# A change to a kernel

A Trainium2 kernel in raw Bass. Each change is traced through the code before it is run; then its result is given, and at the end why.

## The inputs

From the reference program:

~~~python
kernel_name = 'mk_decoder_preln_d1_seqx_r8_3be545'
~~~

The reference program's inputs, by name, type and shape:

~~~text
x: float32 [4, 256, 256]
itok_BxS_13_99985: int32 [4, 256]
ctx_2048: float32 [4, 256, 256]
L0_attn_W_attn: float32 [256, 768]
L0_attn_W_proj: float32 [256, 256]
L0_attn_lambda_q1: float32 [256]
L0_attn_lambda_k1: float32 [256]
L0_attn_lambda_q2: float32 [256]
L0_attn_lambda_k2: float32 [256]
L0_ffn_router_w: float32 [256, 8]
L0_ffn_w1: float32 [8, 256, 1024]
L0_ffn_w2: float32 [8, 512, 256]
L0_ffn_w_gate: float32 [256, 1024]
L0_ffn_w_up: float32 [256, 1024]
L0_ffn_w_down: float32 [1024, 256]
~~~

## The kernel

This version passes the check below. Parts that the changes do not touch are left out, as marked.

~~~python
from contextlib import ExitStack
import numpy as np
import concourse.bass as bass
from concourse import mybir
F32 = mybir.dt.float32
F32R = mybir.dt.float32r
BF16 = mybir.dt.bfloat16
I32 = mybir.dt.int32
U32 = mybir.dt.uint32
ALU = mybir.AluOpType
ACT = mybir.ActivationFunctionType
AXX = mybir.AxisListType.X
P = 128
B, S, D = 4, 256, 256
T = B * S
TT = T // P
TB = S // P
HALF = T // 2
TH = HALF // P
KD = D // P
H = 16
HD = D // H
HP = 32
Q4 = 4
NQ = H // Q4
LAMBDA_INIT = 0.2
SCALE = float(HD // 2) ** -0.5
EPS = 1e-5
Q_PARTS = (0, 0, 1, 0, 2, 1)
K_PARTS = (0, 1, 0, 2, 0, 1)
NT = len(Q_PARTS)
PIECES = (((0, S), (S, HALF)), ((HALF, T),))
KS_ROWS = NT * HD
KA_ROWS = KS_ROWS + 3
XE = 4
VOCAB = 12500
PER_X = VOCAB // XE
E = 8
INTER = 512
SHARED = 1024
NM = (T * 2 + E * (P - 1)) // P
MAGIC = float(0x5F3759DF)
HEADS_IN_SLOT = (2, 2, 1, 1, 2, 1, 1, 1)
HEADS_AT_END = (3, 2)
SBUF_FROM, SBUF_TO = 16512, 229344
HIGH_LAG, LOW_LAG = 2, 3
WARM_UP = 3
def decoder_layer(nc, x, ids, ctxT, w_qk, w_v, w_proj, lam_vecs, router_w, w1, w2, w_gate, w_up, w_down,
                  ident_c, coef_c, iota_c, before_c, tiles_c, out):
    with ExitStack() as ctx:
        places, free = {}, [SBUF_FROM]
        def sb(name, shape, dt=F32, over=None):
            if over is None:
                places[name] = free[0]
                free[0] += -(-int(np.prod(shape[1:])) * mybir.dt.size(dt) // 32) * 32
                assert free[0] <= SBUF_TO
            else:
                places[name] = places[over[0]] + 4 * over[1]
            return nc.alloc_sbuf_tensor_at(name, shape, dt, offset=places[name], align_bytes=32)
        def sem(name):
            return ctx.enter_context(nc.semaphore(name))
        xs = sb("xs", [P, TT, D])
        hn = sb("hn", [P, TT, D])
        hT = sb("hT", [P, KD, T])
# ... lines 65 to 67 left out
        pre = sb("pre", [P, 6144])
# ... lines 69 to 74 left out
        wsg = pre[:, 0:4096].rearrange("p (o k f) -> p o k f", o=2, k=KD)
# ... lines 76 to 99 left out
        ct = sb("ct", [P, XE, KD, D])
        moe = sb("moe", [P, 3584])
        xmask = moe[:, 0:2048].bitcast(BF16).rearrange("p (e t) -> p e t", e=XE)
        xt = moe[:, 0:512].rearrange("p (s d) -> p s d", s=2)
        xtT = moe[:, 512:1024].rearrange("p (s t) -> p s t", s=2)
        ma = moe[:, 1024:2048].rearrange("p (s f) -> p s f", s=2)
        maT = moe[:, 2048:3072].rearrange("p (s f) -> p s f", s=2)
        ysb = moe[:, 3072:3584].rearrange("p (s d) -> p s d", s=2)
        idb = moe[:, 2048:3072].bitcast(I32)
        hTh = sb("hTh", [P, KD, T], F32R, over=("hT", 0))
        hTl = sb("hTl", [P, KD, T], F32R, over=("early", 0))
        cth = sb("cth", [P, XE, KD, D], F32R, over=("mid", 0))
        ctl = sb("ctl", [P, XE, KD, D], F32R, over=("mid", 2048))
        aTh = sb("aTh", [P, XE * KD, HALF], F32R, over=("big", W2O))
        aTl = sb("aTl", [P, XE * KD, HALF], F32R, over=("big", W2O + 4096))
        am = ct[:, :, :, :].rearrange("p e k d -> p (e k d)").rearrange("p (s t) -> p s t", s=4)
        zrow = sb("zrow", [P, D])
        before = sb("before", [P, P])
        beforeb = sb("beforeb", [P, P], BF16)
        onesb = sb("onesb", [P, P], BF16)
        tiles = sb("tiles", [1, NM, E - 1])
        tge = sb("tge", [1, NM, E - 1])
        eidf = sb("eidf", [1, NM])
        eid = sb("eid", [1, NM], I32)
        chosen = sb("chosen", [P, TT, E], BF16)
        cnt = sb("cnt", [P, 6, E])
        posf = sb("posf", [P, TT, E])
        posm = sb("posm", [P, 2, TT, E])
        posr = sb("posr", [P, 2, TT])
        pos = sb("pos", [P, 2 * TT], U32)
        aT = mid[:, 0:4096].rearrange("p (f t) -> p f t", f=8)
        sg = mid[:, 4096:5120].rearrange("p (s t) -> p s t", s=2)
        pm = mid[:, 5120:6144].rearrange("p (s t) -> p s t", s=2)
        msg = pm
        rw = sb("rw", [P, KD, E])
        iota = sb("iota", [P, E])
        lg = sb("lg", [P, TT, E])
        mx8 = sb("mx8", [P, TT, 8])
        ix8 = sb("ix8", [P, TT, 8], U32)
        ixf = sb("ixf", [P, TT, 2])
        oh = sb("oh", [P, 2, TT, E])
        gw = sb("gw", [P, 4, TT])
        w1v = big[:, 0:W2O].rearrange("p (e k f) -> p e k f", e=E, k=KD)
        w2v = big[:, W2O:W2O + E * W2S].rearrange("p (e k n) -> p e k n", e=E, k=INTER // P)
        gat = big[:, 0:2 * TT * D].rearrange("p (r t d) -> p r t d", r=2, t=TT)
        ps_s = [ctx.enter_context(nc.psum_tensor(f"ps_s{i}", [P, 512], F32)) for i in range(2)]
        ps_t = [ctx.enter_context(nc.psum_tensor(f"ps_t{i}", [P, 1024], F32)) for i in range(2)]
        ps_o = ctx.enter_context(nc.psum_tensor("ps_o", [P, 512], F32))
        ps_m = ctx.enter_context(nc.psum_tensor("ps_m", [P, 512], F32))
        FIRST_S = (ps_s[0], ps_s[1], ps_o)
        qk_dram = nc.dram_tensor("qk_parts", (2, 3, KD, P, T), BF16, kind="Internal").ap()
        xp_dram = nc.dram_tensor("routed_rows", (NM * P, D), F32, kind="Internal").ap()
        yp_dram = nc.dram_tensor("routed_out", (NM * P, D), F32, kind="Internal").ap()
        mx_dram = nc.dram_tensor("mx_parts", (3, TB, H, P), BF16, kind="Internal").ap()
# ... lines 154 to 161 left out
        ld_rw = sem("ld_rw")
# ... lines 163 to 170 left out
        hT_sb = sem("hT_sb")
# ... lines 172 to 199 left out
        pool_step = sem("pool_step")
        xp_ps = sem("xp_ps")
        xp_sg = sem("xp_sg")
        xp_pm = sem("xp_pm")
        xa_ok = sem("xa_ok")
        xh_ok = sem("xh_ok")
        xl_ok = sem("xl_ok")
        hl_ok = sem("hl_ok")
        cs_ok = sem("cs_ok")
        xy_ps = sem("xy_ps")
        x2_ok = sem("x2_ok")
        lg_ps = sem("lg_ps")
        lg_sb = sem("lg_sb")
        gd_ok = sem("gd_ok")
        ge_ok = sem("ge_ok")
        ch_ok = sem("ch_ok")
        rk_ps = sem("rk_ps")
        pos_ok = sem("pos_ok")
        eid_ok = sem("eid_ok")
        lt_ok = sem("lt_ok")
        ld_lt = sem("ld_lt")
        ld_ws = sem("ld_ws")
        ld_we = sem("ld_we")
        zr_ok = sem("zr_ok")
# ... lines 224 to 227 left out
        ga_ok = sem("ga_ok")
        gy_ps = sem("gy_ps")
# ... lines 230 to 247 left out
        FS, FB = SHARED // P, INTER // P
        block = ctx.enter_context(nc.Block())
        class Steps:
            def __init__(self, eng, s):
                self.eng, self.s, self.n, self.off = eng, s, 0, None
            def done(self, ins):
                self.n += 1
                ins.then_inc(self.s, 1)
            def wait(self):
                self.eng.wait_ge(self.s, self.n if self.off is None else self.off + self.n)
        @block.sync
        def _(sp):
# ... lines 260 to 267 left out
            sp.dma_start(idb, ids.partition_broadcast(P)).then_inc(ld_ids, 16)
            sp.dma_start(rw[:], router_w.rearrange("(k p) e -> p k e", p=P)).then_inc(ld_rw, 16)
            for hf in range(2):
                tok = slice(hf * HALF, (hf + 1) * HALF)
                for w in range(2):
                    sp.wait_ge(qk_h, 4 * hf + 2 * w + 2)
                    sp.wait_ge(qk_l, 4 * hf + 2 * w + 2)
                    for j in range(3):
                        sp.dma_start(qk_dram[w, j, :, :, tok].rearrange("b p t -> p b t"),
                                     parts[:, w, j, :, tok]).then_inc(qk_out[w], 16)
                for piece, (t0, t1) in enumerate(PIECES[hf]):
                    for dst, w, of in ((qst, 0, Q_PARTS), (kst, 1, K_PARTS)):
# ... lines 280 to 284 left out
            def aug(b):
                sp.wait_ge(nm_ready, b + 1)
                sp.dma_start(mx_dram.rearrange("j t h n -> (t h) j n"), nmp[:, :, :]).then_inc(aug_out, 16)
                sp.wait_ge(aug_out, 16 * b + 16)
                for tt in range(TB):
                    sp.dma_start(qst[KS_ROWS:KA_ROWS, :, bass.ds(b * S + tt * P, P)],
                                 mx_dram[:, tt, :, :]).then_inc(aug_in, 16)
            for b in range(B):
                if b > 0:
                    sp.wait_ge(aug_in, 32 * b)
                aug(b)
                if b == 1:
                    sp.dma_start(ct[:], ctxT).then_inc(ld_ct, 16)
                    sp.wait_ge(zr_ok, 1)
                    sp.dma_start(xp_dram.rearrange("(n p) d -> p n d", p=P),
# ... lines 300 to 302 left out
            for o, w in enumerate((w_gate, w_up)):
                sp.dma_start(wsg[:, o, :, :], w.rearrange("(k p) f -> p k f", p=P)).then_inc(ld_ws, 16)
            sp.dma_start(wsd, w_down.rearrange("(k p) n -> p k n", p=P)).then_inc(ld_ws, 16)
            for e in range(E):
                sp.dma_start(w1v[:, e, :, :], w1[e].rearrange("(k p) f -> p k f", p=P)).then_inc(ld_we, 16)
# ... lines 308 to 310 left out
            def load_rows(i, par):
                sp.wait_ge(xT_ps, i + 1)
                sp.dma_start(xt[:, par, :], xp_dram[bass.ds(i * P, P), :]).then_inc(ld_xt[par], 16)
# ... lines 314 to 323 left out
        def _(pool):
# ... lines 325 to 339 left out
            for e in range(1, XE):
# ... lines 341 to 346 left out
                pool.wait_ge(pool_step, steps)
                pool.tensor_tensor(xmask[:, e - 1, :], xge[:, a, :], xge[:, c, :], ALU.subtract).then_inc(pool_step, 1)
                steps += 1
                pool.wait_ge(pool_step, steps)
                if e == XE - 1:
                    pool.tensor_copy(xmask[:, e, :], xge[:, c, :]).then_inc(mask_ok, 1)
            def vcopy(b, src):
                pool.wait_ge(pv_done, 8 * b + 2)
                pool.tensor_copy(vaug[:, :, :, 0:HD], src).then_inc(vaug_ok, 1)
            pool.wait_ge(v_sb, 4)
            pool.wait_ge(s_const, 2)
            vcopy(0, vall[:, 0:TB, :, :])
            pool.wait_ge(ld_ct, 16)
            pool.wait_ge(qk_out[0], 96)
            pool.wait_ge(qk_out[1], 96)
            pool.tensor_copy(cth[:, :, :, :], ct[:]).then_inc(cs_ok, 1)
            pool.wait_ge(cs_ok, 1)
            pool.tensor_tensor(ctl[:, :, :, :], ct[:], cth[:, :, :, :].bitcast(F32), ALU.subtract).then_inc(cs_ok, 1)
            with pool.Fori(1, B) as b:
                vcopy(b, vall[:, bass.ds(b * TB, TB), :, :])
            pool.wait_ge(mask_ok, 1)
            pool.wait_ge(cs_ok, 2)
            for n in range(2 * XE * KD):
                hf, e, fb = n // 8, (n % 8) // 2, n % 2
                pool.wait_ge(xp_pm, n + 1)
                if n >= 4:
                    pool.wait_ge(xh_ok, n - 3)
                    pool.wait_ge(xl_ok, n - 3)
                pool.tensor_tensor(am[:, n % 4, :], pm[:, n % 2, :], xmask[:, e, hf * HALF:(hf + 1) * HALF],
                                   ALU.mult).then_inc(xa_ok, 1)
            pool.wait_ge(pos_ok, 1)
            pool.wait_ge(zr_out, 16)
            for t in range(TT):
                for r in range(2):
                    pool.indirect_dma_start(out=xp_dram[:, :],
                                            out_offset=bass.IndirectOffsetOnAxis(ap=pos[:, r * TT + t:r * TT + t + 1], axis=0),
                                            in_=hn[:, t, :], in_offset=None).then_inc(scat, 16)
            def store_rows(i, par):
                pool.wait_ge(my_sb, i + 3)
                pool.dma_start(yp_dram[bass.ds(i * P, P), :], ysb[:, par, :]).then_inc(y_out[par], 16)
# ... lines 387 to 398 left out
        def _(act):
            act.dma_start(ident[:], ident_c).then_inc(ld_ident, 16)
            act.dma_start(wqk[:], w_qk).then_inc(ld_wqk, 16)
            act.dma_start(wv[:], w_v).then_inc(ld_wv, 16)
            act.sem_inc(p_ready, 2)
            act.sem_inc(o_evac, 1)
            act.wait_ge(lam_dot, 2)
            act.activation(lam[:, 2:4], lam[:, 0:2], ACT.Exp).then_inc(lam_exp, 1)
            def evac_hT(stage, hf, banks):
                for k in range(KD):
                    n = 4 * stage + 2 * hf + k + 1
                    act.wait_ge(hT_ps, n)
                    act.activation((hTh if stage == 1 else hT)[:, k, hf * HALF:(hf + 1) * HALF], banks[k],
                                   ACT.Copy).then_inc(hT_sb, 1)
            for hf in range(2):
                evac_hT(0, hf, (ps_s[0][:], ps_s[1][:]))
                if hf == 0:
                    act.wait_ge(coef_ok, 1)
                for n in range(4 * hf, 4 * hf + 4):
                    w, blk = (n % 4) // 2, n % 2
                    bank = ps_t[(n % 4) // 2][:, (n % 2) * 512:(n % 2 + 1) * 512]
                    act.wait_ge(qk_ps, n + 1)
                    if n >= 2:
                        act.wait_ge(qk_t, n - 1)
                    sc = coef[:, 0:1] if w == 0 else 1.0
                    act.activation(fq[:, n % 2, :], bank, ACT.Copy, scale=sc).then_inc(qk_f, 1)
                    act.activation(parts[:, w, 0, blk, hf * HALF:(hf + 1) * HALF], bank, ACT.Copy, scale=sc).then_inc(qk_h, 1)
                for i, bank in enumerate((ps_o, ps_m)):
                    t = hf * TH + 2 * i
                    act.wait_ge(v_ps, 2 * hf + i + 1)
                    act.activation(vall[:, t:t + 2, :, :], bank[:].rearrange("p (t h d) -> p t h d", t=2, h=H),
                                   ACT.Copy).then_inc(v_sb, 1)
            def weights(b, i):
                act.wait_ge(t_ready, 8 * b + i + 1)
                act.wait_ge(pv_done, 8 * b + i + 1)
                act.activation(pt[:, i % 2, :], ps_t[i % 2][:], ACT.Exp).then_inc(p_ready, 1)
            def batch(b, following):
                for i in range(2, 8):
                    weights(b, i)
                    if i % 2 == 0 or i == 7:
                        q = i // 2 - 1 if i < 7 else NQ - 1
                        act.wait_ge(pv_done, 8 * b + 2 * q + 4)
                        act.wait_ge(ot_ready, 4 * b + q + 1)
                        act.activation(osb[:, q, :], ps_o[:, 0:S], ACT.Copy).then_inc(o_evac, 1)
                for i in range(2):
                    following(i)
                act.wait_ge(bt_ready, b + 2)
                act.activation(onT.rearrange("p t k n -> p (t k n)"), ps_m[:], ACT.Copy).then_inc(onT_ok, 1)
            for i in range(2):
                weights(0, i)
            with act.Fori(0, B - 1) as b:
                batch(b, lambda i: weights(b + 1, i))
            def hidden_silu(n):
                act.wait_ge(xp_ps, n + 1)
                if n >= 2:
                    act.wait_ge(xp_pm, n - 1)
                act.activation(sg[:, n % 2, :], ps_t[(n % 4) // 2][:, (n % 2) * 512:(n % 2 + 1) * 512],
                               ACT.Silu).then_inc(xp_sg, 1)
            evac_hT(1, 0, (ps_s[0][:], ps_s[1][:]))
            batch(B - 1, hidden_silu)
            LB = (ps_o[:], ps_m[:])
            def hidden_high(n):
                act.wait_ge(xa_ok, n + 1)
                if n == 0:
                    act.wait_ge(pv_done, 8 * B + 2)
                if n == 8:
                    act.wait_ge(xy_ps, TH)
                act.activation(aTh[:, n % 8, :], am[:, n % 4, :], ACT.Copy).then_inc(xh_ok, 1)
            for hf in range(2):
                for n in range(8 * hf, 8 * hf + 8 + HIGH_LAG):
                    if 2 <= n < 8 * hf + 8:
                        hidden_silu(n)
                    if n >= 8 * hf + HIGH_LAG:
                        hidden_high(n - HIGH_LAG)
                evac_hT(1 + hf, 1 - hf, LB)
            def shared_act(hf, fs):
                for f in fs:
                    m = FS * hf + f
                    act.wait_ge(gu_ps, m + 1)
                    if m >= 2:
                        act.wait_ge(ga_ok, m - 1)
                    act.activation(sg[:, m % 2, :], ps_t[m % 2][:, 0:512], ACT.Silu).then_inc(gu_sg, 1)
            def tile_in(i, par):
                act.wait_ge(xT_ps, i + 3)
                act.wait_ge(mu_ps, i + 1)
                act.activation(xtT[:, par, :], ps_o[:, 0:D], ACT.Copy).then_inc(xT_sb, 1)
            def tile_silu(i, par):
                act.wait_ge(mg_ps, i + 1)
                act.wait_ge(ma_ok, i + 1)
                act.activation(msg[:, par, :], ps_t[par][:, 0:INTER], ACT.Silu).then_inc(m_sg, 1)
            def tile_turn(i, par):
                act.wait_ge(at_ps, i + 3)
                act.wait_ge(my_ps, i + 1)
                act.activation(maT[:, par, :], ps_m[:], ACT.Copy).then_inc(at_sb, 1)
            shared_act(0, range(0, 2))
            evac_hT(2, 1, LB)
            shared_act(0, range(2, 4))
            act.wait_ge(gd_ok, 1)
            act.activation(gw[:, 1, :], gw[:, 0, :], ACT.Exp).then_inc(ge_ok, 1)
            shared_act(0, range(4, FS))
            tile_in(0, 0)
            tile_silu(0, 0)
            with act.Fori(0, NM // 2) as j:
                for par in range(2):
                    i = 2 * j + par
                    tile_in(i + 1, 1 - par)
                    tile_turn(i, par)
                    tile_silu(i + 1, 1 - par)
            tile_turn(NM - 1, 0)
            shared_act(1, range(FS))
        @block.vector
        def _(dve):
            mine = Steps(dve, dve_step)
            dve.sem_inc(s_used, 2)
            def layernorm(t0, t1, arrived=lambda t: None):
                for t in range(t0, t1):
                    arrived(t)
                    mine.done(dve.bn_stats(st6[:, t, :], xs[:, t, :]))
                mine.wait()
                for t in range(t0, t1):
                    mine.done(dve.bn_aggr(mv[:, t, :], st6[:, t, :]))
                mine.wait()
                ts = slice(t0, t1)
                var, half, y, a, c = (nw[:, i, ts] for i in range(5))
                mine.done(dve.tensor_scalar(var, mv[:, ts, 1], EPS, None, ALU.add))
                mine.wait()
                mine.done(dve.tensor_scalar(half.bitcast(I32), var.bitcast(I32), 1, None, ALU.logical_shift_right))
                mine.wait()
                mine.done(dve.tensor_scalar(y.bitcast(I32), half.bitcast(I32), -1.0, MAGIC, ALU.mult, ALU.add))
                mine.wait()
                for _ in range(3):
                    mine.done(dve.tensor_tensor(a, y, y, ALU.mult))
                    mine.wait()
                    mine.done(dve.scalar_tensor_tensor(out=c, in0=a, scalar=-0.5, in1=var, op0=ALU.mult, op1=ALU.mult))
                    mine.wait()
                    mine.done(dve.scalar_tensor_tensor(out=y, in0=c, scalar=1.5, in1=y, op0=ALU.add, op1=ALU.mult))
                    mine.wait()
                for t in range(t0, t1):
                    dve.tensor_scalar(hn[:, t, :], xs[:, t, :], mv[:, t, 0:1], nw[:, 2, t:t + 1],
                                      ALU.subtract, ALU.mult).then_inc(h_ready, 1)
            layernorm(0, TH, lambda t: dve.wait_ge(ld_x[0], 16))
            dve.wait_ge(ld_c, 48)
# ... lines 541 to 550 left out
            for hf in range(2):
                for n in range(4 * hf, 4 * hf + 4):
# ... lines 553 to 555 left out
                    dve.wait_ge(qk_h, n + 1)
                    dve.tensor_tensor(tq[:, n % 2, :], fq[:, n % 2, :], high, ALU.subtract).then_inc(qk_t, 1)
                    dve.wait_ge(qk_t, n + 1)
                    mine.done(dve.tensor_copy(middle, tq[:, n % 2, :]))
                    mine.wait()
                    dve.tensor_tensor(low, tq[:, n % 2, :], middle, ALU.subtract).then_inc(qk_l, 1)
            def score_max(n, h, bank):
                dve.wait_ge(s_ready, n + 1)
                dve.tensor_reduce(rmax[:, :, h:h + 1], bank[:].rearrange("p (t s) -> p t s", t=TB),
                                  AXX, ALU.max).then_inc(s_used, 1)
            def minus_max(b):
                dve.wait_ge(rm_T, b + 1)
                if not (isinstance(b, int) and b == 0):
                    dve.wait_ge(aug_out, 16 * b)
                dve.tensor_scalar(nmf[:, 0, :], ps_m[0:2 * H, 0:P], -1.0, None, ALU.mult).then_inc(nm_read, 1)
                dve.wait_ge(nm_read, b + 1)
                mine.done(dve.tensor_copy(nmp[:, 0, :], nmf[:, 0, :]))
# ... lines 573 to 576 left out
                mine.wait()
                dve.tensor_tensor(nmp[:, 2, :], nmf[:, 1, :], nmp[:, 1, :], ALU.subtract).then_inc(nm_ready, 1)
            def normalise(b, q):
                dve.wait_ge(ot_ready, 4 * b + q + 5)
                quad = ps_m[:, 0:TB * P].rearrange("p (t j c) -> p t j c", t=TB, j=Q4)
                mine.done(dve.reciprocal(rcp[:], quad[:, :, :, HD]))
                mine.wait()
                if q == 0:
                    dve.wait_ge(bt_ready, b + 1)
                dve.tensor_tensor(onn[:, :, Q4 * q:Q4 * (q + 1), :], quad[:, :, :, 0:HD],
                                  rcp[:].unsqueeze(3).broadcast_to([P, TB, Q4, HD]), ALU.mult).then_inc(on_ready, 1)
            dve.sem_inc(x1_ok, 1)
            for b in range(2):
# ... lines 590 to 592 left out
                minus_max(b)
            def add_attention(b, tok):
                dve.wait_ge(pr_ready, b + 1)
                dve.scalar_tensor_tensor(out=tok, in0=ps_m[:], scalar=1.0 - LAMBDA_INIT, in1=tok,
                                         op0=ALU.mult, op1=ALU.add).then_inc(x1_ok, 1)
            def batch(b, more, tok):
                heads = iter(range(H))
                def maxima(n):
                    if more:
                        for _ in range(n):
                            h = next(heads)
                            score_max(H * b + 2 * H + h, h, ps_s[h % 2])
# ... lines 605 to 615 left out
            def rows_of(b):
                return xflat[:, bass.ds(b * (TB * D), TB * D)]
# ... lines 618 to 624 left out
            layernorm(0, TH, lambda t: dve.wait_ge(x1_ok, 3))
            def low_hT(stage, hf, banks):
                for k in range(KD):
                    dve.wait_ge(hT_sb, 4 * stage + 2 * hf + k + 1)
                    tok = slice(hf * HALF, (hf + 1) * HALF)
                    dve.tensor_tensor(hTl[:, k, tok], banks[k], hTh[:, k, tok].bitcast(F32), ALU.subtract).then_inc(hl_ok, 1)
            def hidden(n):
                dve.wait_ge(xp_sg, n + 1)
                if n >= 2:
                    dve.wait_ge(xa_ok, n - 1)
                dve.tensor_tensor(pm[:, n % 2, :], ps_t[(n % 4) // 2][:, (n % 2) * 512:(n % 2 + 1) * 512],
                                  sg[:, n % 2, :], ALU.mult).then_inc(xp_pm, 1)
            def hidden_low(n):
                dve.wait_ge(xh_ok, n + 1)
                dve.tensor_tensor(aTl[:, n % 8, :], am[:, n % 4, :], aTh[:, n % 8, :].bitcast(F32),
                                  ALU.subtract).then_inc(xl_ok, 1)
            def add_experts(t):
                dve.wait_ge(xy_ps, t + 1)
                dve.tensor_tensor(xs[:, t, :], ps_s[t % 2][:, 0:D], xs[:, t, :], ALU.add).then_inc(x2_ok, 1)
# ... lines 644 to 668 left out
                if n >= 8 + LOW_LAG:
                    hidden_low(n - LOW_LAG)
            dve.wait_ge(x2_ok, TH)
            layernorm(0, 2)
            for t in range(TH, TH + 2):
                add_experts(t)
            layernorm(2, TH)
            for t in range(TH + 2, TT):
                add_experts(t)
            dve.wait_ge(x2_ok, TT)
            layernorm(TH, TT)
            def shared_mult(hf, fs):
                for f in fs:
                    m = FS * hf + f
                    dve.wait_ge(gu_sg, m + 1)
                    if hf == 1:
                        dve.wait_ge(gy_ps, TH)
                    dve.tensor_tensor(aT[:, f, :], ps_t[m % 2][:, 512:1024], sg[:, m % 2, :], ALU.mult).then_inc(ga_ok, 1)
            shared_mult(0, range(0, 2))
            dve.wait_ge(lg_ps, 1)
            mine.done(dve.tensor_copy(lg[:], ps_o[:, 0:TT * E].rearrange("p (t e) -> p t e", t=TT)))
            mine.wait()
            for t in range(TT):
                mine.done(dve.max(mx8[:, t, :], lg[:, t, :]))
            mine.wait()
            for t in range(TT):
                mine.done(dve.max_index(ix8[:, t, :], mx8[:, t, :], lg[:, t, :]))
            dve.tensor_tensor(gw[:, 0, :], mx8[:, :, 1], mx8[:, :, 0], ALU.subtract).then_inc(gd_ok, 1)
            mine.wait()
            mine.done(dve.tensor_copy(ixf[:], ix8[:, :, 0:2]))
# ... lines 699 to 704 left out
            def shared_add(hf):
                for t in range(hf * TH, hf * TH + TH):
                    dve.wait_ge(gy_ps, t + 1)
                    dve.tensor_tensor(xs[:, t, :], ps_s[t % 2][:, 0:D], xs[:, t, :], ALU.add).then_inc(gy_ok, 1)
# ... lines 709 to 735 left out
            dve.tensor_copy(pos[:], posr[:].rearrange("p r t -> p (r t)")).then_inc(pos_ok, 1)
            dve.wait_ge(ge_ok, 1)
            mine.done(dve.tensor_scalar(gw[:, 2, :], gw[:, 1, :], 1.0, None, ALU.add))
            mine.wait()
            mine.done(dve.reciprocal(gw[:, 3, :], gw[:, 2, :]))
            mine.wait()
            mine.done(dve.tensor_tensor(gw[:, 0, :], gw[:, 3, :], gw[:, 1, :], ALU.mult))
            shared_mult(0, range(4, FS))
            shared_add(0)
            dve.sem_inc(ma_ok, 2)
            dve.sem_inc(my_sb, 2)
            def tile_mult(i, par):
                dve.wait_ge(m_sg, i + 1)
                dve.wait_ge(mu_ps, i + 3)
                dve.wait_ge(at_ps, i + 1)
                dve.tensor_tensor(ma[:, par, :], ps_t[par][:, 512:1024], msg[:, par, :], ALU.mult).then_inc(ma_ok, 1)
            def tile_out(i, par, stored):
                dve.wait_ge(my_ps, i + 3)
                if stored is not None:
                    dve.wait_ge(y_out[par], stored)
                dve.tensor_copy(ysb[:, par, :], ps_s[par][:, 0:D]).then_inc(my_sb, 1)
            tile_mult(0, 0)
            tile_mult(1, 1)
            tile_out(0, 0, None)
            tile_mult(2, 0)
            tile_out(1, 1, None)
            with dve.Fori(1, NM // 2) as j:
                for par in range(2):
                    i = 2 * j + par
                    tile_mult(i + 1, 1 - par)
                    tile_out(i, par, 16 * j)
            tile_out(NM - 1, 0, 16 * (NM // 2))
            shared_mult(1, range(FS))
            for hf in range(2):
                dve.wait_ge(gath[hf], 32 * TH)
                for t in range(hf * TH, hf * TH + TH):
                    dve.wait_ge(gy_ok, TH)
                    for r, w in ((0, 3), (1, 0)):
                        ins = dve.scalar_tensor_tensor(out=xs[:, t, :], in0=gat[:, r, t, :], scalar=gw[:, w, t:t + 1],
                                                       in1=xs[:, t, :], op0=ALU.mult, op1=ALU.add)
                        if r == 0:
                            mine.done(ins)
                            mine.wait()
                    if hf == 0:
                        ins.then_inc(fin_ok, 1)
                    else:
                        mine.done(ins)
                        mine.wait()
# ... lines 784 to 786 left out
        @block.tensor
        def _(pe):
            def transposes(stage, hf, banks):
                for k in range(KD):
                    pe.wait_ge(h_ready, 8 * stage + TH * (hf + 1))
                    n = 4 * stage + 2 * hf + k
                    if n >= 2:
                        pe.wait_ge(hT_sb, n - 1)
                    if n >= 6:
                        pe.wait_ge(hl_ok, min(n - 5, 4))
                    for t in range(TH):
                        last = pe.transpose(banks[k][:, t * P:(t + 1) * P], hn[:, hf * TH + t, k * P:(k + 1) * P], ident[:])
                    last.then_inc(hT_ps, 1)
            pe.sem_inc(pv_done, 2)
            pe.sem_inc(xT_ps, 2)
            pe.sem_inc(mu_ps, 2)
            pe.sem_inc(my_ps, 2)
            pe.sem_inc(at_ps, 2)
            pe.wait_ge(ld_ident, 16)
            for _ in range(WARM_UP):
                pe.matmul(ps_t[0][:, 0:512], ident[:], ident[:].unsqueeze(1).broadcast_to([P, 4, P]), start=True, stop=True)
            pe.wait_ge(ld_wqk, 16)
            for hf in range(2):
                tok = slice(hf * HALF, (hf + 1) * HALF)
                transposes(0, hf, ps_s)
                pe.wait_ge(hT_sb, 2 * hf + 2)
                for n in range(4 * hf, 4 * hf + 4):
                    if hf == 1:
# ... lines 815 to 822 left out
                for i, bank in enumerate((ps_o, ps_m)):
# ... lines 824 to 830 left out
                    last.then_inc(v_ps, 1)
            def scores(bank, h, rows, keys):
                for tt in range(TB):
                    last = pe.matmul(bank[:, tt * S:(tt + 1) * S], rows(h, tt), keys(h), start=True, stop=True)
                last.then_inc(s_ready, 1)
            def rows_of(b):
                return (lambda h, tt: qst[0:KS_ROWS, h, bass.ds(b * S + tt * P, P)],
                        lambda h: kst[0:KS_ROWS, h, bass.ds(b * S, S)])
            def max_rows(b):
                pe.wait_ge(s_used, H * b + H + 2)
                pe.transpose(ps_m[0:2 * H, 0:P], rmax[:, :, :].rearrange("p t h -> p (t h)"), ident[:]).then_inc(rm_T, 1)
            def exps_in(b, i):
                q, st = i // 2, i % 2
                if i == 0:
                    pe.wait_ge(aug_in, 32 * b + 32)
                pe.wait_ge(p_ready, 8 * b + i + 1)
                for j in range(Q4):
                    h = Q4 * q + j
                    last = pe.matmul(ps_t[i % 2][:, j * S:(j + 1) * S], kst[0:KA_ROWS, h, bass.ds(b * S + st * P, P)],
                                     qst[0:KA_ROWS, h, bass.ds(b * S, S)], start=True, stop=True)
                last.then_inc(t_ready, 1)
            def batch(b, more, following, fill=lambda n: None):
# ... lines 853 to 855 left out
                def maxima(n):
                    if more:
                        for _ in range(n):
                            h = next(heads)
                            pe.wait_ge(s_used, H * b + 2 * H + h + 1)
                            scores(ps_s[h % 2], h, rows, keys)
                def values(i):
                    q, st = i // 2, i % 2
                    pe.wait_ge(p_ready, 8 * b + i + 3)
                    if st == 0:
                        pe.wait_ge(o_evac, 4 * b + q + 1)
                    for j in range(Q4):
                        h = Q4 * q + j
                        last = pe.matmul(ps_o[HP * j:HP * (j + 1), 0:S], vaug[:, st, h, :], pt[:, i % 2, j * S:(j + 1) * S],
                                         start=(st == 0), stop=(st == TB - 1))
                    last.then_inc(pv_done, 1)
                def turn_quad(q):
                    pe.wait_ge(o_evac, 4 * b + q + 2)
                    if q == 0:
                        pe.wait_ge(x1_ok, b + 1)
                        pe.wait_ge(nm_read, b + 2 if more else B)
                    else:
                        pe.wait_ge(on_ready, 4 * b + q)
                    for tt in range(TB):
                        last = pe.transpose(ps_m[:, tt * P:(tt + 1) * P], osb[:, q, tt * P:(tt + 1) * P], ident[:])
                    last.then_inc(ot_ready, 1)
# ... lines 882 to 919 left out
            for b in range(2):
                pe.wait_ge(qk_in[b], 192)
                rows, keys = rows_of(b)
                for h in range(H):
                    n = H * b + h
                    if n >= len(FIRST_S):
                        pe.wait_ge(s_used, n + 3 - len(FIRST_S))
                    scores(FIRST_S[n % len(FIRST_S)], h, rows, keys)
                if b == 1:
# ... lines 929 to 941 left out
            def experts_up(n):
                hf, e, fb = n // 8, (n % 8) // 2, n % 2
                if n == 0:
                    pe.wait_ge(cs_ok, 2)
                    pe.wait_ge(hl_ok, 2)
                    pe.wait_ge(p_ready, 8 * B + 2)
                if n >= 4:
                    pe.wait_ge(xp_pm, n - 3)
                if n == 8:
                    pe.wait_ge(hl_ok, 4)
                bank = ps_t[(n % 4) // 2][:, (n % 2) * 512:(n % 2 + 1) * 512]
                w, tok = slice(fb * P, (fb + 1) * P), slice(hf * HALF, (hf + 1) * HALF)
# ... lines 954 to 958 left out
            for hf in range(2):
                for n in range((4, 8)[hf], 8 * hf + 8):
                    experts_up(n)
                for ts in ((0, 1), (2,), (3,)):
                    for i in range(XE * KD):
                        if ts[0] == 0:
                            pe.wait_ge(xl_ok, 8 * hf + i + 1)
                        for t in ts:
                            if i == 0 and hf * TH + t >= 2:
                                pe.wait_ge(x2_ok, hf * TH + t - 1)
                            rows = slice(t * P, (t + 1) * P)
                            for j, (u, v) in enumerate(((aTh, cth), (aTh, ctl), (aTl, cth))):
                                last = pe.matmul(ps_s[t % 2][:, 0:D], u[:, i, rows], v[:, i // 2, i % 2, :],
                                                 start=(i == 0 and j == 0), stop=(i == XE * KD - 1 and j == 2))
                            if i == XE * KD - 1:
                                last.then_inc(xy_ps, 1)
                    if hf == 0 and ts[0] == 0:
                        transposes(1, 1, (ps_o, ps_m))
            transposes(2, 0, (ps_o, ps_m))
            def shared_up(hf, fs):
                tok = slice(hf * HALF, (hf + 1) * HALF)
                for f in fs:
                    m = FS * hf + f
                    if m >= 2:
                        pe.wait_ge(ga_ok, m - 1)
                    for o in range(2):
                        for k in range(KD):
                            last = pe.matmul(ps_t[m % 2][:, o * 512:(o + 1) * 512], wsg[:, o, k, f * P:(f + 1) * P],
                                             hT[:, k, tok], start=(k == 0), stop=(k == KD - 1))
                    last.then_inc(gu_ps, 1)
            def shared_down(hf):
                pe.wait_ge(ga_ok, FS * (hf + 1))
                for t in range(TH):
                    tt = hf * TH + t
                    if t >= 2:
                        pe.wait_ge((gy_ok, fin_ok)[hf], tt - 1)
                    for f in range(FS):
                        last = pe.matmul(ps_s[tt % 2][:, 0:D], aT[:, f, t * P:(t + 1) * P], wsd[:, f, :],
                                         start=(f == 0), stop=(f == FS - 1))
                    last.then_inc(gy_ps, 1)
            pe.wait_ge(xp_pm, 16)
            pe.wait_ge(ld_ws, 48)
            pe.wait_ge(hT_sb, 10)
            shared_up(0, range(0, 2))
            transposes(2, 1, (ps_o, ps_m))
            pe.wait_ge(ld_rw, 16)
            pe.wait_ge(hT_sb, 12)
            for tt in range(TT):
                for k in range(KD):
                    last = pe.matmul(ps_o[:, tt * E:(tt + 1) * E], hT[:, k, tt * P:(tt + 1) * P], rw[:, k, :],
                                     start=(k == 0), stop=(k == KD - 1))
            last.then_inc(lg_ps, 1)
            shared_up(0, range(2, 4))
            pe.wait_ge(ch_ok, 1)
            pe.wait_ge(lt_ok, 2)
            pe.matmul(ps_m[:, 0:TT * E], beforeb[:], chosen[:].rearrange("p t e -> p (t e)"), start=True, stop=False,
                      skip_group_check=True)
            for t in range(TT - 1):
                later = TT - 1 - t
                pe.matmul(ps_m[:, (t + 1) * E:TT * E], onesb[:], chosen[:, t:t + 1, :].broadcast_to([P, later, E]),
                          start=False, stop=False, skip_group_check=True)
            for t in range(TT):
                last = pe.matmul(ps_m[:, TT * E:TT * E + E], onesb[:], chosen[:, t, :], start=False, stop=(t == TT - 1),
                                 skip_group_check=True)
            last.then_inc(rk_ps, 1)
            shared_up(0, range(4, FS))
            shared_down(0)
            def expert_of(i):
                return pe.value_load(eid[0:1, bass.ds(i, 1)], min_val=0, max_val=E - 1)
            def turn_rows(i, par, loads):
                pe.wait_ge(ld_xt[par], loads)
                pe.wait_ge(xT_sb, i) if not isinstance(i, int) or i > 0 else None
                for k in range(KD):
                    last = pe.transpose(ps_o[:, k * P:(k + 1) * P], xt[:, par, k * P:(k + 1) * P], ident[:])
                last.then_inc(xT_ps, 1)
            def up(i, par):
                e = expert_of(i)
                pe.wait_ge(xT_sb, i + 1)
                pe.wait_ge(ma_ok, i + 1)
                for o, done in ((0, mg_ps), (1, mu_ps)):
                    for k in range(KD):
                        last = pe.matmul(ps_t[par][:, o * 512:(o + 1) * 512], xtT[:, par, k * P:(k + 1) * P],
                                         big[:, bass.ds(e * W1S + (2 * k + o) * INTER, INTER)],
                                         start=(k == 0), stop=(k == KD - 1))
                    last.then_inc(done, 1)
            def turn_hidden(i, par):
                pe.wait_ge(ma_ok, i + 3)
                pe.wait_ge(at_sb, i) if not isinstance(i, int) or i > 0 else None
                for f in range(FB):
                    last = pe.transpose(ps_m[:, f * P:(f + 1) * P], ma[:, par, f * P:(f + 1) * P], ident[:])
                last.then_inc(at_ps, 1)
            def down(i, par):
                e = expert_of(i)
                pe.wait_ge(at_sb, i + 1)
                pe.wait_ge(my_sb, i + 1)
                for f in range(FB):
                    last = pe.matmul(ps_s[par][:, 0:D], maT[:, par, f * P:(f + 1) * P],
                                     big[:, bass.ds(e * W2S + W2O + f * D, D)], start=(f == 0), stop=(f == FB - 1))
                last.then_inc(my_ps, 1)
            pe.wait_ge(eid_ok, 1)
            pe.wait_ge(ld_we, 16 * 2 * E)
            pe.wait_ge(gy_ok, TH)
            turn_rows(0, 0, 16)
            up(0, 0)
            with pe.Fori(0, NM // 2) as j:
                for par in range(2):
                    i = 2 * j + par
                    turn_rows(i + 1, 1 - par, 16 * j + 16 * (par + 1))
                    turn_hidden(i, par)
                    up(i + 1, 1 - par)
                    down(i, par)
            turn_hidden(NM - 1, 0)
            down(NM - 1, 0)
            pe.wait_ge(ma_ok, NM + 2)
            pe.wait_ge(my_sb, NM + 2)
            shared_up(1, range(FS))
            shared_down(1)
def _consts():
    p = np.arange(P)
    ident = np.eye(P, dtype=np.float32)
    first = (p % HD) < HD // 2
    coef = np.stack([np.where(first, SCALE, 0.0), np.where(first, 0.0, -SCALE)], axis=1).astype(np.float32)
    iota = np.tile(np.arange(E, dtype=np.float32), (P, 1))
    before = (p[:, None] < p[None, :]).astype(np.float32)
    tiles = np.repeat(np.arange(NM, dtype=np.float32)[:, None], E - 1, axis=1)[None]
    return {"ident": ident, "coef": coef, "iota": iota, "before": before, "tiles": tiles}
def kernel(x, itok_BxS_13_99985, ctx_2048, L0_attn_W_attn, L0_attn_W_proj, L0_attn_lambda_q1, L0_attn_lambda_k1,
# ... lines 1086 to 1089 left out
    C = D // 2
# ... lines 1091 to 1110 left out
    for name, a in arrays.items():
        a = np.ascontiguousarray(a)
        feeds[f"in_{name}"] = a
        args.append(nc.dram_tensor(f"in_{name}", a.shape, mybir.dt.from_np(a.dtype), kind="ExternalInput").ap())
    args.append(nc.dram_tensor("out_0", (B, S, D), F32, kind="ExternalOutput").ap())
# ... lines 1116 to 1119 left out
~~~

## The check

Each version is built for the chip and then run in the instruction-level simulator with its race detector on. The run must end, and the outputs must be finite and agree with the reference within bounds. A version can fail by a data race, a semaphore race, a deadlock, NaN or inf, wrong values, a read of memory that it has not written, or a refusal by the build. The simulator fills memory that was never written with NaN and refuses most reads of bytes that still belong to an earlier tile.

## Change 1, to the kernel above

~~~diff
--- before.py
+++ after.py
@@ -112,6 +112,12 @@
         ctl = sb("ctl", [P, XE, KD, D], F32R, over=("mid", 2048))
         aTh = sb("aTh", [P, XE * KD, HALF], F32R, over=("big", W2O))
         aTl = sb("aTl", [P, XE * KD, HALF], F32R, over=("big", W2O + 4096))
+        rw = sb("rw", [P, KD, E])
+        rwh = sb("rwh", [P, KD, E], F32R)
+        rwl = sb("rwl", [P, KD, E], F32R)
+        wsh = [sb("wsh_a", [P, 2, KD, INTER], F32R, over=("moe", 1536)),
+               sb("wsh_b", [P, 2, KD, INTER], F32R, over=("ct", 0))]
+        wsl = sb("wsl", [P, 2, KD, SHARED], F32R, over=("pre", 0))
         am = ct[:, :, :, :].rearrange("p e k d -> p (e k d)").rearrange("p (s t) -> p s t", s=4)
         zrow = sb("zrow", [P, D])
         before = sb("before", [P, P])
@@ -131,7 +137,6 @@
         sg = mid[:, 4096:5120].rearrange("p (s t) -> p s t", s=2)
         pm = mid[:, 5120:6144].rearrange("p (s t) -> p s t", s=2)
         msg = pm
-        rw = sb("rw", [P, KD, E])
         iota = sb("iota", [P, E])
         lg = sb("lg", [P, TT, E])
         mx8 = sb("mx8", [P, TT, 8])
@@ -206,6 +211,9 @@
         xl_ok = sem("xl_ok")
         hl_ok = sem("hl_ok")
         cs_ok = sem("cs_ok")
+        rs_ok = sem("rs_ok")
+        wh_ok = sem("wh_ok")
+        wl_ok = sem("wl_ok")
         xy_ps = sem("xy_ps")
         x2_ok = sem("x2_ok")
         lg_ps = sem("lg_ps")
@@ -362,6 +370,10 @@
             pool.tensor_copy(cth[:, :, :, :], ct[:]).then_inc(cs_ok, 1)
             pool.wait_ge(cs_ok, 1)
             pool.tensor_tensor(ctl[:, :, :, :], ct[:], cth[:, :, :, :].bitcast(F32), ALU.subtract).then_inc(cs_ok, 1)
+            pool.wait_ge(ld_rw, 16)
+            pool.tensor_copy(rwh[:], rw[:]).then_inc(rs_ok, 1)
+            pool.wait_ge(rs_ok, 1)
+            pool.tensor_tensor(rwl[:], rw[:], rwh[:].bitcast(F32), ALU.subtract).then_inc(rs_ok, 1)
             with pool.Fori(1, B) as b:
                 vcopy(b, vall[:, bass.ds(b * TB, TB), :, :])
             pool.wait_ge(mask_ok, 1)
@@ -374,6 +386,13 @@
                     pool.wait_ge(xl_ok, n - 3)
                 pool.tensor_tensor(am[:, n % 4, :], pm[:, n % 2, :], xmask[:, e, hf * HALF:(hf + 1) * HALF],
                                    ALU.mult).then_inc(xa_ok, 1)
+            for i in range(2):
+                pool.wait_ge(wh_ok, i + 1)
+                fs = slice(i * INTER, (i + 1) * INTER)
+                pool.tensor_tensor(wsl[:, :, :, fs].rearrange("p o k f -> p (o k) f"),
+                                   wsg[:, :, :, fs].rearrange("p o k f -> p (o k) f"),
+                                   wsh[i][:, :, :, :].bitcast(F32).rearrange("p o k f -> p (o k) f"),
+                                   ALU.subtract).then_inc(wl_ok, 1)
             pool.wait_ge(pos_ok, 1)
             pool.wait_ge(zr_out, 16)
             for t in range(TT):
@@ -408,7 +427,7 @@
                 for k in range(KD):
                     n = 4 * stage + 2 * hf + k + 1
                     act.wait_ge(hT_ps, n)
-                    act.activation((hTh if stage == 1 else hT)[:, k, hf * HALF:(hf + 1) * HALF], banks[k],
+                    act.activation((hT if stage == 0 else hTh)[:, k, hf * HALF:(hf + 1) * HALF], banks[k],
                                    ACT.Copy).then_inc(hT_sb, 1)
             for hf in range(2):
                 evac_hT(0, hf, (ps_s[0][:], ps_s[1][:]))
@@ -470,7 +489,15 @@
                         hidden_silu(n)
                     if n >= 8 * hf + HIGH_LAG:
                         hidden_high(n - HIGH_LAG)
-                evac_hT(1 + hf, 1 - hf, LB)
+                if hf == 0:
+                    evac_hT(1, 1, LB)
+            act.wait_ge(ld_ws, 48)
+            for i, left in enumerate((xa_ok, xl_ok)):
+                act.wait_ge(left, 2 * XE * KD)
+                act.activation(wsh[i][:, :, :, :].rearrange("p o k f -> p (o k) f"),
+                               wsg[:, :, :, i * INTER:(i + 1) * INTER].rearrange("p o k f -> p (o k) f"),
+                               ACT.Copy).then_inc(wh_ok, 1)
+            evac_hT(2, 0, LB)
             def shared_act(hf, fs):
                 for f in fs:
                     m = FS * hf + f
@@ -496,6 +523,7 @@
             act.wait_ge(gd_ok, 1)
             act.activation(gw[:, 1, :], gw[:, 0, :], ACT.Exp).then_inc(ge_ok, 1)
             shared_act(0, range(4, FS))
+            shared_act(1, range(0, FS // 2))
             tile_in(0, 0)
             tile_silu(0, 0)
             with act.Fori(0, NM // 2) as j:
@@ -505,7 +533,7 @@
                     tile_turn(i, par)
                     tile_silu(i + 1, 1 - par)
             tile_turn(NM - 1, 0)
-            shared_act(1, range(FS))
+            shared_act(1, range(FS // 2, FS))
         @block.vector
         def _(dve):
             mine = Steps(dve, dve_step)
@@ -675,6 +703,7 @@
             layernorm(2, TH)
             for t in range(TH + 2, TT):
                 add_experts(t)
+            low_hT(2, 0, (ps_o[:], ps_m[:]))
             dve.wait_ge(x2_ok, TT)
             layernorm(TH, TT)
             def shared_mult(hf, fs):
@@ -685,6 +714,7 @@
                         dve.wait_ge(gy_ps, TH)
                     dve.tensor_tensor(aT[:, f, :], ps_t[m % 2][:, 512:1024], sg[:, m % 2, :], ALU.mult).then_inc(ga_ok, 1)
             shared_mult(0, range(0, 2))
+            low_hT(2, 1, (ps_o[:], ps_m[:]))
             dve.wait_ge(lg_ps, 1)
             mine.done(dve.tensor_copy(lg[:], ps_o[:, 0:TT * E].rearrange("p (t e) -> p t e", t=TT)))
             mine.wait()
@@ -742,6 +772,7 @@
             mine.done(dve.tensor_tensor(gw[:, 0, :], gw[:, 3, :], gw[:, 1, :], ALU.mult))
             shared_mult(0, range(4, FS))
             shared_add(0)
+            shared_mult(1, range(0, FS // 2))
             dve.sem_inc(ma_ok, 2)
             dve.sem_inc(my_sb, 2)
             def tile_mult(i, par):
@@ -765,7 +796,7 @@
                     tile_mult(i + 1, 1 - par)
                     tile_out(i, par, 16 * j)
             tile_out(NM - 1, 0, 16 * (NM // 2))
-            shared_mult(1, range(FS))
+            shared_mult(1, range(FS // 2, FS))
             for hf in range(2):
                 dve.wait_ge(gath[hf], 32 * TH)
                 for t in range(hf * TH, hf * TH + TH):
@@ -793,7 +824,7 @@
                     if n >= 2:
                         pe.wait_ge(hT_sb, n - 1)
                     if n >= 6:
-                        pe.wait_ge(hl_ok, min(n - 5, 4))
+                        pe.wait_ge(hl_ok, n - 5)
                     for t in range(TH):
                         last = pe.transpose(banks[k][:, t * P:(t + 1) * P], hn[:, hf * TH + t, k * P:(k + 1) * P], ident[:])
                     last.then_inc(hT_ps, 1)
@@ -981,10 +1012,13 @@
                     m = FS * hf + f
                     if m >= 2:
                         pe.wait_ge(ga_ok, m - 1)
+                    high, fh, fw = wsh[f // 4], slice(f % 4 * P, (f % 4 + 1) * P), slice(f * P, (f + 1) * P)
                     for o in range(2):
                         for k in range(KD):
-                            last = pe.matmul(ps_t[m % 2][:, o * 512:(o + 1) * 512], wsg[:, o, k, f * P:(f + 1) * P],
-                                             hT[:, k, tok], start=(k == 0), stop=(k == KD - 1))
+                            terms = ((high[:, o, k, fh], hTh), (high[:, o, k, fh], hTl), (wsl[:, o, k, fw], hTh))
+                            for j, (u, v) in enumerate(terms):
+                                last = pe.matmul(ps_t[m % 2][:, o * 512:(o + 1) * 512], u, v[:, k, tok],
+                                                 start=(k == 0 and j == 0), stop=(k == KD - 1 and j == 2))
                     last.then_inc(gu_ps, 1)
             def shared_down(hf):
                 pe.wait_ge(ga_ok, FS * (hf + 1))
@@ -998,15 +1032,17 @@
                     last.then_inc(gy_ps, 1)
             pe.wait_ge(xp_pm, 16)
             pe.wait_ge(ld_ws, 48)
-            pe.wait_ge(hT_sb, 10)
+            pe.wait_ge(wl_ok, 1)
+            pe.wait_ge(hl_ok, 6)
             shared_up(0, range(0, 2))
             transposes(2, 1, (ps_o, ps_m))
-            pe.wait_ge(ld_rw, 16)
-            pe.wait_ge(hT_sb, 12)
+            pe.wait_ge(rs_ok, 2)
+            pe.wait_ge(hl_ok, 8)
             for tt in range(TT):
-                for k in range(KD):
-                    last = pe.matmul(ps_o[:, tt * E:(tt + 1) * E], hT[:, k, tt * P:(tt + 1) * P], rw[:, k, :],
-                                     start=(k == 0), stop=(k == KD - 1))
+                rows = slice(tt * P, (tt + 1) * P)
+                terms = [(u[:, k, rows], v[:, k, :]) for k in range(KD) for u, v in ((hTh, rwh), (hTh, rwl), (hTl, rwh))]
+                for j, (u, v) in enumerate(terms):
+                    last = pe.matmul(ps_o[:, tt * E:(tt + 1) * E], u, v, start=(j == 0), stop=(j == len(terms) - 1))
             last.then_inc(lg_ps, 1)
             shared_up(0, range(2, 4))
             pe.wait_ge(ch_ok, 1)
@@ -1021,8 +1057,10 @@
                 last = pe.matmul(ps_m[:, TT * E:TT * E + E], onesb[:], chosen[:, t, :], start=False, stop=(t == TT - 1),
                                  skip_group_check=True)
             last.then_inc(rk_ps, 1)
+            pe.wait_ge(wl_ok, 2)
             shared_up(0, range(4, FS))
             shared_down(0)
+            shared_up(1, range(0, FS // 2))
             def expert_of(i):
                 return pe.value_load(eid[0:1, bass.ds(i, 1)], min_val=0, max_val=E - 1)
             def turn_rows(i, par, loads):
@@ -1058,6 +1096,7 @@
             pe.wait_ge(eid_ok, 1)
             pe.wait_ge(ld_we, 16 * 2 * E)
             pe.wait_ge(gy_ok, TH)
+            pe.wait_ge(ga_ok, FS + FS // 2)
             turn_rows(0, 0, 16)
             up(0, 0)
             with pe.Fori(0, NM // 2) as j:
@@ -1071,7 +1110,7 @@
             down(NM - 1, 0)
             pe.wait_ge(ma_ok, NM + 2)
             pe.wait_ge(my_sb, NM + 2)
-            shared_up(1, range(FS))
+            shared_up(1, range(FS // 2, FS))
             shared_down(1)
 def _consts():
     p = np.arange(P)
~~~

### Trace

1. Hunks in order.
- New F32R tiles `rwh`, `rwl`; `wsh_a` over `moe` words 1536..3583; `wsh_b` over `ct` (2048 words); `wsl` over `pre` words 0..4095, the bytes of `wsg`. `rw` moves up.
- New semaphores `rs_ok`, `wh_ok`, `wl_ok`.
- Pool: splits `rw` into `rwh`/`rwl`; writes `wsl = wsg - wsh[i]` after `wh_ok`.
- ACT: stage 2 evacuates into `hTh`; two copies `wsg` to `wsh[i]`; `shared_act(1, 0..3)` moves before the tile loop.
- DVE: `low_hT(2, 0)`, `low_hT(2, 1)`; `shared_mult(1, 0..3)` moves before the tile loop.
- PE: `hl_ok` wait unclamped; `shared_up` and the router use three F32R terms; waits on `wl_ok`, `hl_ok`, `rs_ok`, `ga_ok`; `shared_up(1, 0..3)` early, `shared_up(1, 4..7)` late.

2. Lifetimes of `moe`. Word ranges: `xmask` 0..2047, `xt` 0..511, `xtT` 512..1023, `ma` 1024..2047, `maT` 2048..3071, `ysb` 3072..3583. `wsh_a` is 2·2·512 = 2048 words, 1536..3583, so it ends at the end of `moe` and covers the tail of `xmask`, `ma[:, 1]`, `maT` and `ysb`.
- The write waits `xa_ok >= 16`; the Pool loop runs n = 0..15, and its sixteenth increment marks the last `xmask` read. `idb` (2048..3071) feeds the masks, which precede `mask_ok`; its reading lines are left out.
- PE's readers: `high = wsh[f // 4]`, so f = 0..3 use `wsh_a`: `shared_up(0, 0..1)`, `(0, 2..3)`, `(1, 0..3)`. All come before `pe.wait_ge(ga_ok, FS + FS // 2)`, which is 12.
- Can a tile-loop write land in `wsh_a` early? `tile_mult(0, 0)` follows `shared_mult(1, 0..3)` on DVE, whose last trip m = 11 waited `gu_sg >= 12`, behind `gu_ps >= 12`, the last `wsh_a` matmul. `maT` is written after `at_ps >= 3`, `ysb` after `my_ps >= 3`, both from PE instructions past the wait on 12. This explains the moved half, and it closes.

3. `wsh_b` over `ct`/`am`. Last writers of `am`: Pool, n = 15. Readers: `hidden_high` (ACT) and `hidden_low` (DVE, behind `xh_ok`). The copy i = 1 waits `xl_ok >= 16`; `hidden_low(15)` waited `xh_ok >= 16`, which waited `xa_ok >= 16`. All accesses are covered. f = 4..7 read it, the late ones after the tile loop, and no printed tile-loop line touches `ct`.

4. `wsl` over `wsg`. Both have shape [P, 2, KD, 1024], so element (o, k, f) has the same address in both; the subtract is exactly in place. Trip i waits `wh_ok >= i + 1`, so ACT has finished reading that half. ACT's copy i = 1 reads columns 512..1023 while Pool trip 0 writes columns 0..511: interleaved ranges, disjoint bytes. PE reads `wsl` columns f·128: f < 4 after `wl_ok >= 1`, f >= 4 after `wl_ok >= 2`. `ld_ws >= 48` is three DMAs of 16, the full count, and Pool inherits it through `wh_ok`.

5. Operand legality. F32R tiles are written by ACT Copy, Pool `tensor_copy` and Pool `tensor_tensor` in SBUF only; the F32R matmul operands are read under the names that wrote them (`wsh`, `wsl`, `rwh`, `rwl`, `hTh`, `hTl`). Outputs are 512 columns, one bank. The router output is 8 fp32 columns with M = 128; whether F32R restricts so small a moving size, the Trainium skill does not say. `pool.wait_ge(rs_ok, 1)` separates the two Pool instructions on `rwh`.

6. `hl_ok` counts. Stage 1 gives 4, as `experts_up` waits for 4 at n = 8; `low_hT(2, 0)` gives 5, 6; `low_hT(2, 1)` gives 7, 8. Transposes n = 8, 9 wait 3, 4 (as before); n = 10, 11 wait 5, 6, the reads of `ps_o` and `ps_m` by `low_hT(2, 0)`. `low_hT` waits `hT_sb >= 9, 10`, then 11, 12, so ACT and DVE never share a bank at once. The router waits `hl_ok >= 8` before writing `ps_o`; the rank matmuls into `ps_m` come later on PE.

7. Overwriting `hTh`/`hTl` in stage 2. `transposes(2, 0)` follows every `experts_up` on PE, and matmuls complete in program order by the Trainium skill, "TensorE: Matmul & The Clock Gate"; `hT_ps >= 9` therefore covers the earlier reads. `hTl` lies over `early`, whose extent and other users are left out, as are parts of `batch`, `experts_up`, `kernel`, `minus_max`; `hTl` now lives until the final `shared_up`. An overlap with `wsd` or `gat` cannot be tested here.

8. `hT_sb` count on ACT. The old loop ran `evac_hT(1, 1)` and `evac_hT(2, 0)`; the new code keeps both. Later comes `shared_act(0, 0..1)`, then `evac_hT(2, 1, LB)`. Totals: 4 + 4 + 2 + 2 = 12. This agrees.

9. A cycle in the middle section?
- ACT: `ld_ws`, `xa_ok 16`, `xl_ok 16`, copies, then `evac_hT(2, 0)` needing `hT_ps 9`. PE issues that after `h_ready >= 20`, from `layernorm(2, TH)`, which precedes `low_hT(2, 0)` on DVE. `hidden_low` ends before those layernorms. No cycle.
- `ld_ws` is issued by SP behind left-out waits; the expert down matmuls do not need ACT past `hidden_high(15)`, so they proceed.
- PE `shared_up(0, 0..1)` needs `wl_ok 1` and `hl_ok 6`; then `transposes(2, 1)` needs `h_ready 24` from `layernorm(TH, TT)`. DVE runs `shared_mult(0, 0..1)`, then `low_hT(2, 1)` waits `hT_sb 11`, from ACT after `hT_ps 11`. The router follows `hl_ok 8`, and DVE then waits `lg_ps`. Each wait has its producer earlier.
- Pool reaches `wl_ok` before `pos_ok`, which depends on the router. The direction is consistent.

10. The early `shared_up(1, 0..3)`, m = 8..11. PE waits `ga_ok >= 7, 8, 9, 10`. `shared_mult(1, ·)` waits `gy_ps >= 4`, given by `shared_down(0)`, issued just before, so `aT[:, f]` is free. ACT waits `gu_ps`, `ga_ok >= m - 1` for the `sg` slot. `up(0, 0)` writes `ps_t[0]` after `ga_ok >= 12`, when both banks are drained. `aT[:, 0..3]` (`mid` 0..2047) is held across the tile loop, which uses `msg` at 5120..6143 only.

11. Semaphore order: `dve.sem_inc(ma_ok, 2)` and `my_sb` now come after `shared_mult(1, 0..3)`. Waiters need values 1 and 2, met only by that increment, and 3 upward by instruction increments; PE's wait comes after `ga_ok 12`. Does `load_rows` write `xt` (0..511) into `wsh_a`? The ranges are disjoint.

12. The late half, m = 12..15. PE waits `ma_ok >= NM + 2` and `my_sb >= NM + 2`, then `ga_ok >= 11, 12, 13, 14`; `shared_down(1)` waits 16. m = 12 writes `ps_t[0]`, last read by `tile_mult(NM - 1)`, covered by `ma_ok`. `hTh` half 1 is intact, as no printed line writes it again.

13. Accumulation. Each `shared_up` group has one `start` in its own bank (o·512); router groups run one after another, each complete before the next `start` clears the bits. High·high + high·low + low·high drops only the low·low term. Space grows by 128 bytes per partition; the total cannot be formed.

14. Weighing. No printed line shows a certain fault. The riskiest new access is `wsh_a` inside `moe`, closed by `act.wait_ge(xa_ok, 16)` before the write and by `pe.wait_ge(ga_ok, FS + FS // 2)` with DVE's order after it. The open items are the longer life of `hTl` over `early` (a possible race or stale read) and the build's view of `wsl` sharing bytes with the DMA-written `wsg`. The forecast is a pass.

Verdict before the run: it passes the check (chance of passing: 66 in 100).

### Result

The version passed the check.

## Why change 1 passed

A near version failed with a data race:

~~~text
PsumBankConflict: PSUM bank conflict (core 0): PE WRITE(ps_t0) and the earlier DVE READ(ps_t0) both use PSUM bank 3, partitions 0-31, and nothing orders them: the earlier instruction is DVE instruction #421 and engine PE is only synchronized with DVE instructions through #420.
Prior Instruction I-1724 : DVE TensorTensor wait:S[gy_ps]>=4 out=[dt.float32@mid_63_set+1024:[[6144, 128], [1, 512]]] in=[dt.float32@ps_t0_set+512:[[1024, 128], [1, 512]], dt.float32@mid_63_set+4096:[[6144, 128], [1, 512]]] op=AluOpType.mult  update:S[ga_ok]++1
[cut]
~~~

From that version to this one:

~~~diff
--- before.py
+++ after.py
@@ -1097,4 +1097,5 @@
             pe.wait_ge(ld_we, 16 * 2 * E)
             pe.wait_ge(gy_ok, TH)
+            pe.wait_ge(ga_ok, FS + FS // 2)
             turn_rows(0, 0, 16)
             up(0, 0)
~~~

The weak place is the hand-over of `ps_t` from the moved `shared_up(1, range(0, FS // 2))` to the tile loop. The rule comes from the Trainium skill, "PSUM — Partial Sum Buffer": two engines on one bank × quadrant need a semaphore on the earlier instruction's completion, and an increment made by the sequencer, with no wait for that instruction and no drain before it, is not one.

I-1724 is `shared_mult(1, ·)` at f = 2, m = 10. Its output `mid`+1024 is `aT[:, 2]`, and it reads `ps_t[0][:, 512:1024]`; its completion makes `ga_ok` 11. PE's last wait in `shared_up` (m = 11) is `ga_ok >= 10`, which fits "through #420" against #421. The PE instruction is cut from the message; in PE's program order the next write to `ps_t[0][:, 512:1024]` after m = 10 is the o = 1 matmul of `up(0, 0)`. That function's `pe.wait_ge(ma_ok, i + 1)` is met by `dve.sem_inc(ma_ok, 2)`, which the message shows was not counted as ordering. `gy_ok >= TH` comes from `shared_add(0)`, earlier on DVE.

`pe.wait_ge(ga_ok, FS + FS // 2)` waits for 12, covering m = 10 on `ps_t[0]` and m = 11 on `ps_t[1]`. In the original kernel, `shared_down(0)` waited `ga_ok >= 8`, which covered every `shared_mult` before `up(0, 0)`. By the same page a collision on the chip gives status 1004 and wrong reads (not run).

The trace in hindsight. Step 10 decided it: "`up(0, 0)` writes `ps_t[0]` after `ga_ok >= 12`, when both banks are drained". No step's conclusion is found false, but step 5's list of the writers of F32R tiles is incomplete: `hTl` is written by the DVE `tensor_tensor` in `low_hT`. Step 14 ranked `wsh_a` riskiest and credited that wait with guarding it; the near run shows the wait guarding the `ps_t[0]` bank. Step 11 did not note that `dve.sem_inc(ma_ok, 2)` signals no completion. Steps 2 (`idb` readers), 7 (`hTl` over `early`) and 9 (waits ahead of `ld_ws`) rested on left-out lines. The pass settles, for the build and simulator only, `hTl`'s longer life, `wsl` over `wsg`, the 8-column F32R router matmul and the space. The trace named no second fault.

To carry over. When matmul work is moved to just before a loop that reuses its PSUM banks, check that the loop's first PE write waits for the completion count of the last moved reader of each bank. A priming `sem_inc` issued after that reader on the same engine, with no wait for the reader's completion and no drain between, does not give that order.
